# A change to a kernel

A Trainium2 kernel in Tile for eight cores. Each change is traced through the code before it is run; then its result is given, and at the end why.

## The inputs

From the reference program:

~~~python
kernel_name = 'mk_xattn_ffn_d1_seqx_r4_beda4d'
~~~

The reference program's inputs, by name, type and shape, before any split over the cores:

~~~text
x: bfloat16 [4, 512, 512]
ctx_1024: bfloat16 [4, 512, 256]
fside_BxSx2_0: bfloat16 [4, 512, 2]
L0_xattn_Wq: bfloat16 [512, 512]
L0_xattn_Wkv: bfloat16 [256, 1024]
L0_xattn_Wout: bfloat16 [512, 512]
L0_xattn_bout: bfloat16 [512]
L0_ffn_w1: bfloat16 [2048, 512]
L0_ffn_w2: bfloat16 [512, 2048]
L0_ffn_gamma: bfloat16 [512]
~~~

## The kernel

This version passes the check below.

~~~python
from contextlib import ExitStack
import ml_dtypes
import numpy as np
import concourse.bass as bass
import concourse.tile as tile
from concourse import mybir
from concourse.libnrt import PhysicalAddress, get_dma_mask_from_physical
F32 = mybir.dt.float32
F16 = mybir.dt.float16
BF = mybir.dt.bfloat16
ALU = mybir.AluOpType
ACT = mybir.ActivationFunctionType
AX = mybir.AxisListType
ENG = mybir.EngineType
MAGIC = 12582912.0
LIMIT = 240.0 * 240.0
GROUPS = [list(range(8))]
def input_shard_spec():
    b = ("core_a", "core_b")
    e = ("core_a", "core_b", "hbm")
    return {
        "x": (b, "hbm", None),
        "ctx_1024": (b, None, None),
        "fside_BxSx2_0": (b, None, None),
        "L0_ffn_w1": (e, None),
        "L0_ffn_w2": (None, e),
    }
def _consts():
    row = np.arange(128)
    bf = ml_dtypes.bfloat16
    f32c = np.zeros((128, 32), np.float32)
    f32c[:, 0:8] = np.tile(10000.0 ** (-np.arange(4) / 4.0) / (2 * np.pi), 2)[None, :]
    f32c[:, 8:12] = (row // 16 % 4)[:, None] == np.arange(4)[None, :]
    f32c[:, 12:20] = (row // 16)[:, None] == np.arange(8)[None, :]
    f32c[:, 20] = 1e-11
    sel = np.zeros((16, 2, 128), np.float32)
    d = row % 16
    sel[8 + d // 2, 0, row] = 1.0
    sel[d // 2, 1, row] = np.where(d % 2 == 0, -1.0, 1.0)
    return np.eye(128).astype(bf), f32c, sel.reshape(16, 256).astype(bf)
def kernel(tc, ins, outs):
    nc = tc.nc
    x, ctx, pos = ins["x"], ins["ctx_1024"], ins["fside_BxSx2_0"]
    Wq, Wkv, Wout = ins["L0_xattn_Wq"], ins["L0_xattn_Wkv"], ins["L0_xattn_Wout"]
    bout, w1, w2, gamma = ins["L0_xattn_bout"], ins["L0_ffn_w1"], ins["L0_ffn_w2"], ins["L0_ffn_gamma"]
    out = outs[0]
    identc, f32c, selc = _consts()
    seld = nc.inline_tensor(selc, name="selc")
    identd = nc.inline_tensor(identc, name="identc")
    f32d = nc.inline_tensor(f32c, name="f32c")
    V, P, S, T = nc.vector, nc.gpsimd, nc.scalar, nc.tensor
    with (
        tc.tile_pool(name="sb", bufs=1) as sb,
        tc.tile_pool(name="wk", bufs=2) as wk,
        tc.psum_pool(name="psq", bufs=2) as psq,
        tc.psum_pool(name="psu", bufs=1) as psu,
        tc.psum_pool(name="psm", bufs=1) as psm,
        ExitStack() as order_,
    ):
        every = {ENG.Activation, ENG.Pool, ENG.SP, ENG.DVE, ENG.PE}
        order_.enter_context(tc.manual_schedule(engines=every))
        def sbt(shape, dt, name):
            return sb.tile(shape, dt, name=name)
        once = {}
        def sb1(shape, dt, name):
            if name not in once:
                once[name] = sbt(shape, dt, name)
            return once[name]
        M = psm.tile([128, 512], F32, name="M")
        MK = [psm.tile([128, 512], F32, name=f"MK{i}") for i in range(2)]
        Ub = psu.tile([128, 512], F32, name="Ub")
        def mh(i, dt, n):
            return M[:, 256 * i : 256 * i + 256].bitcast(dt)[:, 0:n]
        ident = sbt([128, 128], BF, "ident")
        ident16 = sbt([128, 128], F16, "ident16")
        cst = sbt([128, 32], F32, "cst")
        sel = sbt([16, 256], BF, "sel")
        pos6 = sbt([128, 6, 2], BF, "pos6")
        xt = sbt([128, 2, 512], BF, "xt")
        ct = sbt([128, 4, 256], BF, "ct")
        wq = [sbt([128, 4, 256], BF, f"wq{i}") for i in range(2)]
        wk_ = [sbt([128, 2, 256], BF, f"wk_{i}") for i in range(2)]
        wv = sbt([128, 2, 512], BF, "wv")
        wo = sbt([128, 4, 512], BF, "wo")
        w1s = sbt([128, 2, 512], BF, "w1s")
        w2s = sbt([128, 4, 256], BF, "w2s")
        gam = sbt([128, 512], BF, "gam")
        bob = sbt([128, 512], BF, "bob")
        xb = sbt([128, 2, 512], BF, "xb")
        wkvv = Wkv.rearrange("(c p) f -> p c f", p=128)
        wqv = Wq.rearrange("(c p) f -> p c f", p=128)
        pid = S.partition_id()
        S.dma_start(out=pos6[:, 4:6, :], in_=pos[0, bass.ds((pid % 2) * 256, 256), :].rearrange("(p t) c -> p t c", t=2))
        D = nc.sync.dma_start
        D(out=xt[:], in_=x[0].rearrange("(p t) f -> p t f", t=2))
        D(out=cst[:], in_=f32d[:, :])
        D(out=pos6[:, 0:4, :], in_=pos[0].rearrange("(p t) c -> p t c", t=4))
        D(out=ct[:], in_=ctx[0].rearrange("(p t) f -> p t f", t=4))
        D(out=ident[:], in_=identd[:, :])
        D(out=sel[:], in_=seld[:, :])
        D(out=wk_[0][:], in_=wkvv[:, :, 0:256])
        D(out=wq[0][:], in_=wqv[:, :, 0:256])
        D(out=wv[:], in_=wkvv[:, :, 512:1024])
        D(out=wk_[1][:], in_=wkvv[:, :, 256:512])
        D(out=wq[1][:], in_=wqv[:, :, 256:512])
        D(out=w1s[:], in_=w1.rearrange("(c p) f -> p c f", p=128))
        D(out=w2s[:], in_=w2.rearrange("(c p) f -> p c f", p=128))
        D(out=wo[:], in_=Wout.rearrange("(c p) f -> p c f", p=128))
        D(out=bob[:], in_=bout[:].partition_broadcast(128))
        D(out=gam[:], in_=gamma[:].partition_broadcast(128))
        one = sbt([128, 1], F32, "one")
        junk = sbt([128, 512], BF, "junk")
        vaug = sbt([128, 4, 32, 18], BF, "vaug")
        onesf = sbt([128, 128], F32, "onesf")
        maskb = sbt([128, 8, 128], BF, "maskb")
        warm = sbt([128, 512], BF, "warm")
        V.memset(warm[:], 0.0)
        V.memset(one[:], 0.0)
        V.memset(vaug[:, :, :, 16], 1.0)
        V.memset(onesf[:], 1.0)
        S.activation(junk[:, 0:1], one[:], ACT.Sin)
        for _ in range(8):
            T.matmul(Ub[:], lhsT=warm[:, 0:128], rhs=warm[:], start=True, stop=True)
        st = sbt([128, 2, 6], F32, "st")
        mv = sbt([128, 2, 2], F32, "mv")
        I32 = mybir.dt.int32
        def rsqrt_steps(y, hv, var, eps):
            tmp = sb1([128, 2], F32, "rsqrt")[:, 0 : y.free_size()]
            yield V.tensor_scalar(hv, var, eps, 0.5, ALU.add, ALU.mult)
            yield V.tensor_scalar(y.bitcast(I32), hv.bitcast(I32), -0.5, float(0x5F3759DF - 2**22), ALU.mult, ALU.add)
            for _ in range(2):
                yield V.tensor_tensor(tmp, y, y, ALU.mult)
                yield V.tensor_tensor(tmp, tmp, hv, ALU.mult)
                yield V.scalar_tensor_tensor(y, tmp, 1.5, y, ALU.subtract, ALU.mult)
        def rsqrt(*a):
            for _ in rsqrt_steps(*a):
                pass
        hv = sbt([128, 2], F32, "hv")
        ys = sbt([128, 2], F32, "ys")
        xc = sbt([128, 2, 512], BF, "xc")
        for t in range(2):
            V.bn_stats(st[:, t, :], xt[:, t, :])
        for t in range(2):
            V.bn_aggr(mv[:, t, :], st[:, t, :])
        turns = sbt([128, 6, 2, 8], F32, "turns")
        rnd = sbt([128, 96], F32, "rnd")
        tab = sbt([128, 6, 16], BF, "tab")
        V.tensor_tensor(turns[:, :, 0, :].rearrange("p t (c j) -> p t c j", c=2), pos6[:].unsqueeze(3).to_broadcast([128, 6, 2, 4]),
                        cst[:, 0:8].rearrange("p (c j) -> p c j", c=2).unsqueeze(1).to_broadcast([128, 6, 2, 4]), ALU.mult)
        V.tensor_scalar(turns[:, :, 1, :], turns[:, :, 0, :], 0.25, None, ALU.add)
        tf = turns[:].rearrange("p t s d -> p (t s d)")
        V.tensor_scalar(rnd[:], tf, MAGIC, MAGIC, ALU.add, ALU.subtract)
        V.tensor_tensor(rnd[:], tf, rnd[:], ALU.subtract)
        rstd = rsqrt_steps(ys[:], hv[:], mv[:, :, 1], 1e-5)
        wks = [sbt([128, 2, 128], BF, "wks0")]
        wqs = [sbt([128, 4, 128], BF, "wqs0")]
        def swap(dst, src, g0, g1):
            a, b = 128 * (g0 % 2), 128 * (g0 % 2) + 128 * (g1 - g0)
            for i in range(2):
                P.tensor_copy(dst[g0 // 2][:, :, a + i : b : 2], src[g0 // 2][:, :, a + 1 - i : b : 2])
        kTa = sbt([128, 4, 512], BF, "kTa")
        qTa = sbt([128, 4, 256], BF, "qTa")
        qma = sbt([128, 32, 256], BF, "qma")
        kT = [kTa[:, g, :] for g in range(4)]
        qT = [qTa[:, g, :] for g in range(4)]
        qm = [qma[:, 8 * g : 8 * g + 8, :] for g in range(4)]
        def mul(nm, g, p, tb, s, n):
            hold[nm, g, s] = wk.tile([128, n], BF, name=f"m{nm}{s}")
            V.tensor_tensor(hold[nm, g, s][:], p, tb[:, s, :], ALU.mult)
        def kp(g, s):
            w = (wk_, wks)[s][g // 2]
            for c in range(2):
                T.matmul(MK[s][:], lhsT=w[:, c, 128 * (g % 2) : 128 * (g % 2) + 128], rhs=cT[:, c, :], start=c == 0, stop=c == 1)
        def km(g, s):
            mul("k", g, MK[s][:], tabk, s, 512)
        def ka(g):
            V.tensor_tensor(kT[g], hold["k", g, 0][:], hold["k", g, 1][:], ALU.add)
        def qp(g, s):
            w = (wq, wqs)[s][g // 2]
            for c in range(4):
                T.matmul(M[:, 256 * s : 256 * s + 256], lhsT=w[:, c, 128 * (g % 2) : 128 * (g % 2) + 128], rhs=xT[:, c, :], start=c == 0, stop=c == 3)
        def qm_(g, s):
            mul("q", g, M[:, 256 * s : 256 * s + 256], tabq, s, 256)
        def qa(g):
            V.tensor_tensor(qT[g], hold["q", g, 0][:], hold["q", g, 1][:], ALU.add)
        def mask(g, t, h0=0, h1=8, E=V):
            E.tensor_tensor(qm[g][:, h0:h1, 128 * t : 128 * t + 128],
                            qT[g][:, 128 * t : 128 * t + 128].unsqueeze(1).to_broadcast([128, h1 - h0, 128]), maskb[:, h0:h1, :], ALU.mult)
        hold, vps = {}, {}
        pairs = [i ^ 1 for i in range(32)]
        def kpc(g, c):
            T.matmul(MK[g % 2][:], lhsT=wk_[g // 2][:, c, 128 * (g % 2) : 128 * (g % 2) + 128], rhs=cT[:, c, :], start=c == 0, stop=c == 1)
        def qpc(g, c0, c1):
            for c in range(c0, c1):
                T.matmul(M[:, 0:256], lhsT=wq[g // 2][:, c, 128 * (g % 2) : 128 * (g % 2) + 128], rhs=xT[:, c, :], start=c == 0, stop=c == 3)
        def kmul(g, s):
            mul("k", g, MK[g % 2][:], tabk, s, 512)
        def qmul(g, s):
            mul("q", g, M[:, 0:256], tabq, s, 256)
        def shuf(nm, g, n):
            hold[nm, g, 2] = wk.tile([128, n], BF, name=f"m{nm}2")
            V.stream_shuffle(hold[nm, g, 2][:], hold[nm, g, 1][:], pairs)
        def sub(nm, g, dst):
            V.tensor_tensor(dst[g], hold[nm, g, 0][:], hold[nm, g, 2][:], ALU.subtract)
        def vp(t, a):
            for c in range(2):
                T.matmul(a, lhsT=cT[:, c, 128 * t : 128 * t + 128], rhs=wv[:, c, :], start=c == 0, stop=c == 1)
            vps[t] = a
        def vev(t, E):
            E(vaug[:, t, :, 0:16], vps[t].rearrange("p (h d) -> p h d", d=16))
        Lt, Pt, U = {}, {}, {}
        order = [(0, 0), (1, 0), (0, 1), (1, 1), (0, 2), (0, 3), (1, 2), (1, 3)]
        steps = [(t, g, kt) for t, g in order for kt in range(4)]
        def qk(s):
            t, g, kt = steps[s]
            L = psq.tile([128, 2, 512], F32, name="L")
            for i in range(2):
                T.matmul(L[:, i, :], lhsT=kT[g][:, 128 * kt : 128 * kt + 128],
                         rhs=qm[g][:, 4 * i : 4 * i + 4, 128 * t : 128 * t + 128], start=True, stop=True)
            Lt[s] = L
        def ex(s):
            p = wk.tile([128, 8, 128], BF, name="Pt", bufs=3)
            S.activation(p[:].rearrange("p h q -> p (h q)"), Lt[s][:].rearrange("p a b -> p (a b)"), ACT.Exp, scale=0.25)
            Pt[s] = p
        def av(s):
            t, g, kt = steps[s]
            if kt == 0:
                i = s // 4 % 2
                U[t, g] = Ub[:, 136 * i : 136 * i + 136].rearrange("p (h d) -> p h d", d=17)
            for h in range(8):
                T.matmul(U[t, g][:, h, :], lhsT=Pt[s][:, h, :], rhs=vaug[:, kt, 8 * g + h, 0:17],
                         start=(kt == 0 and h == 0), stop=kt == 3, skip_group_check=True)
        an = sbt([128, 2, 512], BF, "an")
        aT = sbt([128, 4, 256], BF, "aT")
        def norm(t, g):
            u = U[t, g]
            rc = wk.tile([128, 8], F32, name="rc")
            V.reciprocal(rc[:], u[:, :, 16])
            V.tensor_tensor(an[:, t, 128 * g : 128 * g + 128].rearrange("p (h d) -> p h d", d=16), u[:, :, 0:16],
                            rc[:].unsqueeze(2).to_broadcast([128, 8, 16]), ALU.mult)
        def atr(t, g0, g1):
            if (t, g0) == (1, 3):
                pt = Ub[:, 272:336].bitcast(BF).rearrange("p (g q) -> p g q", g=1)
            else:
                pt = mh(1, BF, 128 * (g1 - g0)).rearrange("p (g q) -> p g q", q=128)
            for g in range(g0, g1):
                T.transpose(pt[:, g - g0, :], an[:, t, 128 * g : 128 * g + 128], ident[:])
            hold["a"] = pt
        def aev(t, g0, g1):
            V.tensor_copy(aT[:, g0:g1, 128 * t : 128 * t + 128], hold["a"])
        blk = sbt([128, 8], BF, "blk")
        sqk = sbt([128, 4, 512], BF, "sqk")
        sqq = sbt([128, 4, 256], BF, "sqq")
        flag = sbt([1, 1], mybir.dt.int32, "flag")
        def sq(g):
            P.tensor_tensor(sqk[:, g, :], kT[g], kT[g], ALU.mult)
            P.tensor_tensor(sqq[:, g, :], qT[g], qT[g], ALU.mult)
        mx = sbt([128, 2], BF, "mx")
        mx2 = sbt([1, 2], F32, "mx2")
        def bound(i):
            if i == 0:
                for g in range(4):
                    for t in range(6):
                        src = sqk[:, g, 128 * t : 128 * t + 128] if t < 4 else sqq[:, g, 128 * (t - 4) : 128 * (t - 3)]
                        o = 32 * t + 8 * g
                        T.matmul(M[:, o : o + 8], lhsT=src, rhs=blk[:], start=True, stop=True)
            elif i == 1:
                V.tensor_reduce(mx[:, 0:1], M[:, 0:128], AX.X, ALU.max)
                V.tensor_reduce(mx[:, 1:2], M[:, 128:192], AX.X, ALU.max)
            elif i == 2:
                pt = mh(0, BF, 256)
                for j in range(2):
                    T.transpose(pt[0:1, 128 * j : 128 * j + 128], mx[:, j : j + 1], ident[:])
            else:
                V.tensor_reduce(mx2[:], mh(0, BF, 256)[0:1, :].rearrange("p (j q) -> p j q", j=2), AX.X, ALU.max)
                V.tensor_scalar(flag[:], mx2[:, 0:1], mx2[:, 1:2], LIMIT, ALU.mult, ALU.is_le)
        def with_max():
            fq = wk.tile([128, 256], BF, name="fq")
            fk = wk.tile([128, 512], BF, name="fk")
            fv = wk.tile([128, 4, 16], BF, name="fv")
            with tc.For_i(0, 32, 1) as h:
                V.tensor_copy(fq[:], qma[:, bass.ds(h, 1), :].rearrange("p o q -> p (o q)"))
                V.tensor_copy(fk[:], kTa[:, bass.ds(h // 8, 1), :].rearrange("p o k -> p (o k)"))
                V.tensor_copy(fv[:], vaug[:, :, bass.ds(h, 1), 0:16].rearrange("p k o d -> p k (o d)"))
                for t in range(2):
                    l = psq.tile([128, 512], F32, name="fl", tag="L")
                    T.matmul(l[:], lhsT=fq[:, 128 * t : 128 * t + 128], rhs=fk[:], start=True, stop=True)
                    nm = wk.tile([128, 1], F32, name="fnm")
                    sm = wk.tile([128, 1], F32, name="fsm")
                    rs = wk.tile([128, 1], F32, name="frs")
                    V.tensor_reduce(nm[:], l[:], AX.X, ALU.max)
                    V.tensor_scalar(nm[:], nm[:], -0.25, None, ALU.mult)
                    p = wk.tile([128, 512], BF, name="fp")
                    pT = wk.tile([128, 512], BF, name="fpT")
                    S.activation(p[:], l[:], ACT.Exp, bias=nm[:], scale=0.25, accum_out=sm[:])
                    pt = psq.tile([128, 512], BF, name="fpt", tag="L")
                    for k in range(4):
                        T.transpose(pt[:, 128 * k : 128 * k + 128], p[:, 128 * k : 128 * k + 128], ident[:])
                    V.tensor_copy(pT[:], pt[:])
                    u = M[:, 0:16]
                    for k in range(4):
                        T.matmul(u, lhsT=pT[:, 128 * k : 128 * k + 128], rhs=fv[:, k, :], start=k == 0, stop=k == 3)
                    V.reciprocal(rs[:], sm[:])
                    V.tensor_scalar(an[:, t, bass.ds(h * 16, 16)], u, rs[:], None, ALU.mult)
        W = {}
        ab = sbt([128, 2], F32, "ab")
        def wsum(i):
            w = (w1s if i == 0 else w2s)[:].rearrange("p a b -> p (a b)")
            V.tensor_reduce(ab[:, i : i + 1], w, AX.X, ALU.add, apply_absolute_value=True)
        def wgather():
            aball = sbt([128, 8, 2], F32, "aball")
            with tc.collective(replica_groups=GROUPS, shared_outs=[aball[:]], sems=1) as cc:
                (recv,) = cc.sems
                inc = cc.remote_dma_broadcast_einops(aball[:], ab[:], remote_sem=recv, repeat="R p f -> S p R f")
                cc.wait_inc(recv, inc, acquire=[aball[:]])
            W["aball"] = aball
        mean = sbt([128, 2], F32, "mean")
        mean127 = sbt([128, 2], F32, "mean127")
        sc = sbt([128, 2], F32, "sc")
        lim = sbt([128, 2, 2], F32, "lim")
        part = sbt([128, 2], F32, "part")
        def wpart():
            V.tensor_reduce(part[:], W["aball"][:].rearrange("p r f -> p f r"), AX.X, ALU.add)
        def wtot():
            T.matmul(M[:, 0:2], lhsT=onesf[:], rhs=part[:], start=True, stop=True)
        def wscale():
            V.tensor_scalar(mean[:], M[:, 0:2], 1.0 / (2048 * 512), 1e-5, ALU.mult, ALU.max)
            V.reciprocal(sc[:], mean[:])
            for j, f in enumerate((1.25, -1.25)):
                V.tensor_scalar(lim[:, j, :], mean[:], f, None, ALU.mult)
            V.tensor_scalar(mean127[:], mean[:], 1.0 / 127.0, None, ALU.mult)
        def wclip(i):
            w = (w1s if i == 0 else w2s)[:].rearrange("p a b -> p (a b)")
            W["c", i] = wk.tile([128, 1024], BF, name="wc", bufs=1)
            V.tensor_scalar(W["c", i][:], w, lim[:, 0, i : i + 1], lim[:, 1, i : i + 1], ALU.min, ALU.max)
        def wround(i):
            W["r", i] = wk.tile([128, 1024], F16, name="wr")
            V.tensor_scalar(W["r", i][:], W["c", i][:], sc[:, i : i + 1], 1536.0, ALU.mult, ALU.add)
            W["t", i] = sbt([128, 1024], BF, f"wt{i}")
        def wtr(i, h):
            pt = MK[h][:].bitcast(F16)[:, 0:512]
            r = W["r", i]
            for j in range(4):
                if i == 0:
                    c, o = 2 * h + j // 2, j % 2
                    src = r[:, 512 * o + 128 * c : 512 * o + 128 * c + 128]
                else:
                    src = r[:, 256 * j + 128 * h : 256 * j + 128 * h + 128]
                T.transpose(pt[:, 128 * j : 128 * j + 128], src, ident16[:])
        def wev(i, h):
            pt = MK[h][:].bitcast(F16)[:, 0:512]
            V.tensor_scalar(W["t", i][:, 512 * h : 512 * h + 512], pt, 1536.0, None, ALU.subtract)
        def wsend(i):
            ev = sbt([128, 8, 1024], BF, f"wt{i}all")
            with tc.collective(replica_groups=GROUPS, shared_outs=[ev[:]], sems=1) as cc:
                (recv,) = cc.sems
                inc = cc.remote_dma_broadcast_einops(ev[:], W["t", i][:], remote_sem=recv, repeat="R p f -> S p R f")
                cc.wait_inc(recv, inc, acquire=[ev[:]])
            W["all", i] = ev
        y2 = [sbt([128, 512], BF, f"y2{t}") for t in range(2)]
        F = {}
        def wouta(t):
            a = MK[t][:]
            T.matmul(a[:], lhsT=ident[:], rhs=xb[:, t, :], start=True, stop=False)
            F["y1p", t] = a
        def woutb(t, g):
            T.matmul(F["y1p", t][:], lhsT=aT[:, g, 128 * t : 128 * t + 128], rhs=wo[:, g, :], start=False, stop=g == 3 or (t, g) == (1, 2), skip_group_check=(t, g) == (1, 3))
        def ln2a(t):
            a = F["y1p", t]
            F["y1", t] = sb1([128, 512], F32, f"y1_{t}")
            s6 = sb1([128, 6], F32, f"s6{t}")
            m2 = sb1([128, 2], F32, f"m2v{t}")
            lv = sb1([128, 1], F32, f"lv{t}")
            sinv = sb1([128, 1], F32, f"sinv{t}")
            V.bn_stats(s6[:], a[:])
            V.bn_aggr(m2[:], s6[:])
            F["ln", t] = m2, lv, sinv
        def ln2s(t):
            m2, lv, sinv = F["ln", t]
            S.activation(lv[:], m2[:, 1:2], ACT.Ln, bias=cst[:, 20:21], scale=1.0 + 1e-6)
            S.activation(sinv[:], lv[:], ACT.Exp, scale=-0.5)
        def ln2g(t):
            a, m2 = F["y1p", t], F["ln", t][0]
            gz = sb1([128, 512], F32, f"gz{t}")
            am = sb1([128, 1], F32, f"am{t}")
            V.scalar_tensor_tensor(gz[:], a[:], m2[:, 0:1], gam[:], ALU.subtract, ALU.mult)
            V.tensor_reduce(am[:], gz[:], AX.X, ALU.max, apply_absolute_value=True)
            F["gz", t] = gz, am
        def ln2r(t):
            (gz, am), sinv = F["gz", t], F["ln", t][2]
            A = sb1([128, 1], F32, f"A{t}")
            rA = sb1([128, 1], F32, f"rA{t}")
            dq = sb1([128, 1], F32, f"dq{t}")
            V.tensor_scalar(A[:], am[:], sinv[:], 1e-5, ALU.mult, ALU.max)
            V.reciprocal(rA[:], A[:])
            V.scalar_tensor_tensor(rA[:], rA[:], 127.0, sinv[:], ALU.mult, ALU.mult)
            F["A", t] = A, rA, dq
        def ln2q(t):
            gz, (A, rA, dq) = F["gz", t][0], F["A", t]
            zq = sb1([128, 512], F16, f"zq{t}")
            V.tensor_scalar(zq[:], gz[:], rA[:], 1536.0, ALU.mult, ALU.add)
            V.tensor_scalar(dq[:], A[:], mean127[:, 0:1], None, ALU.mult)
            F["zq", t], F["dq", t] = zq, dq
        def y1keep(t):
            S.copy(F["y1", t][:], F["y1p", t])
        def ztr(t):
            F["zp", t] = mh(1, F16, 512).rearrange("p (c q) -> p c q", c=4)
            for c in range(4):
                T.transpose(F["zp", t][:, c, :], F["zq", t][:, 128 * c : 128 * c + 128], ident16[:])
        def zev(t):
            zT = sb1([128, 4, 128], BF, f"zT{t}")
            V.tensor_scalar(zT[:], F["zp", t], 1536.0, None, ALU.subtract)
            F["zT", t] = zT
            F["hh", t] = sb1([128, 2048], BF, f"hh{t}")
            F["hm", t] = sb1([128, 4], F32, f"hm{t}")
            F["hq", t] = sb1([128, 2048], F16, f"hq{t}")
            F["hT", t] = sb1([128, 16, 128], BF, f"hT{t}")
        def ffn1(t, b):
            w1v = W["all", 0][:].rearrange("p r (c o) -> p r c o", c=4)
            if b % 2 == 0:
                F["hp", t, b // 2] = psq.tile([128, 2, 512], F32, name="hp", tag="L")
            for c in range(4):
                T.matmul(F["hp", t, b // 2][:, b % 2, :], lhsT=F["zT", t][:, c, :], rhs=w1v[:, 2 * b : 2 * b + 2, c, :], start=c == 0, stop=c == 3)
        def hpiece(t, b):
            return F["hh", t][:, 512 * b : 512 * b + 512]
        def gelu(t, b):
            S.activation(hpiece(t, b), F["hp", t, b // 2][:, b % 2, :], ACT.Gelu, scale=F["dq", t][:])
        def hred(t, i):
            V.tensor_reduce(F["hm", t][:, i : i + 1], hpiece(t, i), AX.X, ALU.max, apply_absolute_value=True)
        def hscale(t):
            hm = F["hm", t]
            A2 = sbt([128, 1], F32, f"A2{t}")
            rA2 = sbt([128, 1], F32, f"rA2{t}")
            dq2 = sbt([128, 1], F32, f"dq2{t}")
            V.tensor_reduce(A2[:], hm[:], AX.X, ALU.max)
            V.tensor_scalar(A2[:], A2[:], 1.0 / 127.0, 1e-5 / 127.0, ALU.mult, ALU.max)
            V.reciprocal(rA2[:], A2[:])
            for b in range(4):
                V.tensor_scalar(F["hq", t][:, 512 * b : 512 * b + 512], hpiece(t, b), rA2[:], 1536.0, ALU.mult, ALU.add)
            V.tensor_scalar(dq2[:], A2[:], mean[:, 1:2], None, ALU.mult)
            F["dq2", t] = dq2
        def htr(t, j):
            pt = F["pth", t, j] = MK[j][:].bitcast(F16).rearrange("p (c q) -> p c q", q=128)
            for c in range(8):
                o = 128 * (8 * j + c)
                T.transpose(pt[:, c, :], F["hq", t][:, o : o + 128], ident16[:])
        def hev(t, j, c0=0, c1=8):
            src, dst = F["pth", t, j][:, c0:c1, :], F["hT", t][:, 8 * j + c0 : 8 * j + c1, :]
            if j == 0:
                S.activation(dst, src, ACT.Copy, bias=-1536.0)
            else:
                V.tensor_scalar(dst, src, 1536.0, None, ALU.subtract)
        def ffn2(acc, t, c0, c1, lo=0, hi=512):
            w2v = W["all", 1][:].rearrange("p r (c o) -> p r c o", c=2)
            for i in range(c0, c1):
                c = (i + 8) % 16
                T.matmul(acc, lhsT=F["hT", t][:, c, :], rhs=w2v[:, c // 2, c % 2, lo:hi], start=i == 0, stop=i == 15)
        def yout(acc, t, lo=0, hi=512):
            V.scalar_tensor_tensor(y2[t][:, lo:hi], acc, F["dq2", t][:], F["y1", t][:, lo:hi], ALU.mult, ALU.add)
        pieces = [(0, 0, 256), (0, 256, 512), (1, 0, 256), (1, 256, 512)]
        gall = [sbt([128, 8, hi - lo], BF, f"gall{i}") for i, (t, lo, hi) in enumerate(pieces)]
        def to_rank0(arm):
            base = arm.logical - arm.logical % 8
            pas = [p for p in map(PhysicalAddress.from_phys, range(arm.pa.phys // 8 * 8, arm.pa.phys // 8 * 8 + 8))]
            rank = {p.to_logical() - base: p for p in pas}
            return arm.logical % 8, rank, lambda r: get_dma_mask_from_physical(rank[r].phys, rank[0].phys)
        ov = out[:].flatten_outer_dims().rearrange("(r p t) f -> p r t f", r=8, t=2)
        def send(cc, i):
            t, lo, hi = pieces[i]
            whole, slot, src = gall[i][:], lambda r: gall[i][:, r, :], y2[t][:, lo:hi]
            for arm in tc.SwitchCoreId([ENG.Pool], n=128):
                me, rank, mask = to_rank0(arm)
                if me == 0:
                    cc.wait_entry_barrier(synchronizes=[whole])
                    cc.wait_inc(cc.sems[i], sum(mask(r).bit_count() for r in range(1, 8)), acquire=[whole])
                else:
                    cc.remote_dma(slot(me), src, remote_sem=cc.sems[i], pid=rank[0].pnc, routing_id=rank[0].rid, dma_engine_mask=mask(me))
        vc = V.tensor_copy
        P.memset(gall[0][:], 0.0)
        P.tensor_copy(maskb[:], cst[:, 12:20].unsqueeze(2).to_broadcast([128, 8, 128]))
        swap(wks, wk_, 0, 1)
        swap(wqs, wq, 0, 1)
        for t in range(2):
            P.tensor_tensor(xb[:, t, :], xt[:, t, :], bob[:], ALU.add)
        cT = sbt([128, 2, 512], BF, "cT")
        xT = sbt([128, 4, 256], BF, "xT")
        tabT = sbt([16, 6, 128], BF, "tabT")
        tabk = sbt([128, 2, 512], BF, "tabk")
        tabq = sbt([128, 2, 256], BF, "tabq")
        tabr = sbt([128, 2, 16], BF, "tabr")
        ptk = psq.tile([128, 2, 512], F32, name="ptab", tag="L")
        pc = psq.tile([128, 2, 512], F32, name="ptc", tag="L")
        px = Ub[:].bitcast(BF).rearrange("p (t c q) -> p t c q", t=2, c=4)
        pcb = pc[:].bitcast(BF)
        ptt = M[:].bitcast(BF)[0:16, 0:768].rearrange("p (t k) -> p t k", t=6)
        ptq = pc[:, :, 256:512]
        S.activation(tab[:].rearrange("p t d -> p (t d)"), rnd[:], ACT.Sin, scale=2 * np.pi)
        for c in range(2):
            for t in range(4):
                T.transpose(pcb[:, c, 128 * t : 128 * t + 128], ct[:, t, 128 * c : 128 * c + 128], ident[:])
        for t in range(4):
            T.transpose(ptt[:, t, :], tab[:, t, :], ident[:])
        S.copy(tabT[:, 0:4, :], ptt[:, 0:4, :])
        for c in range(2):
            vc(cT[:, c, :], pcb[:, c, 0:512])
            next(rstd)
        for t in range(2):
            V.tensor_scalar(xc[:, t, :], xt[:, t, :], mv[:, t, 0:1], None, ALU.subtract)
            next(rstd)
        kp(0, 0)
        for s in range(2):
            T.matmul(ptk[:, s, :], lhsT=sel[:, 128 * s : 128 * s + 128], rhs=tabT[:, 0:4, :], start=True, stop=True)
        for s in range(2):
            S.copy(tabk[:, s, :], ptk[:, s, :])
        for t in range(2):
            for c in range(4):
                T.transpose(px[:, t, c, :], xc[:, t, 128 * c : 128 * c + 128], ident[:])
        for _ in rstd:
            pass
        for t in range(2):
            V.tensor_scalar(tabr[:, t, :], tab[:, 4 + t, :], ys[:, t : t + 1], None, ALU.mult)
        kp(0, 1)
        for t in range(2):
            T.transpose(ptt[:, 4 + t, :], tabr[:, t, :], ident[:])
        vc(xT[:, :, 0:128], px[:, 0])
        vc(xT[:, :, 128:256], px[:, 1])
        S.copy(tabT[:, 4:6, :], ptt[:, 4:6, :])
        va = psq.tile([128, 2, 512], F32, name="va", tag="L")
        vp(0, va[:, 0, :])
        km(0, 0)
        km(0, 1)
        for s in range(2):
            T.matmul(ptq[:, s, :], lhsT=sel[:, 128 * s : 128 * s + 128], rhs=tabT[:, 4:6, :], start=True, stop=True)
        qp(0, 0)
        qp(0, 1)
        vp(1, va[:, 1, :])
        S.copy(tabq[:], ptq)
        S.preload_act_table_set("natural_log_exp_and_others")
        ka(0)
        for s in range(2):
            qm_(0, s)
        qa(0)
        mask(0, 0, 0, 4)
        mask(0, 0, 4, 8)
        for t in range(2):
            vp(2 + t, MK[t][:])
            vev(t, S.copy)
        qk(0)
        qk(1)
        qpc(1, 0, 4)
        vev(2, vc)
        mask(0, 1)
        vev(3, vc)
        V.tensor_copy(blk[:], cst[:, 12:20])
        V.tensor_copy(ident16[:], ident[:])
        def chain(g, k, q, m0, m1):
            return [*((k + c, L(kpc, g, c)) for c in range(2)), (k + 2, L(kmul, g, 0)), (k + 2, L(kmul, g, 1)), (k + 3, L(shuf, "k", g, 512)), (k + 3, L(sub, "k", g, kT)),
                    (q, L(qpc, g, 0, 2)), (q + 1, L(qpc, g, 2, 4)), (q + 2, L(qmul, g, 0)), (q + 2, L(qmul, g, 1)), (q + 3, L(shuf, "q", g, 256)), (q + 3, L(sub, "q", g, qT)),
                    (m0, L(mask, g, 0)), (m1, L(mask, g, 1)), (m1, L(sq, g))]
        L = lambda f, *a: (lambda: f(*a))
        work = [
            (0, L(kpc, 1, 0)), (0, L(qmul, 1, 0)), (0, L(qmul, 1, 1)), (0, L(shuf, "q", 1, 256)), (0, L(sub, "q", 1, qT)),
            (1, L(kpc, 1, 1)), (1, L(kmul, 1, 0)), (1, L(kmul, 1, 1)), (2, L(shuf, "k", 1, 512)), (2, L(sub, "k", 1, kT)),
            (3, L(mask, 1, 0)), (4, L(mask, 1, 1)), (4, L(sq, 0)), (4, L(sq, 1)),
            *((s, L(norm, *order[s // 4 - 1])) for s in range(4, 32, 4)),
            (3, L(wsum, 0)), (4, L(wsum, 1)), (4, wgather),
            *chain(2, 4, 6, 9, 12),
            *chain(3, 8, 10, 13, 16),
            (8, wpart), (8, wtot), (8, wscale),
            (11, L(wclip, 0)), (12, L(wround, 0)), (13, L(wclip, 1)), (14, L(wround, 1)),
            (14, L(wtr, 0, 0)), (15, L(wtr, 0, 1)), (15, L(wev, 0, 0)), (16, L(wev, 0, 1)), (16, L(wsend, 0)),
            (17, L(wtr, 1, 0)), (18, L(wtr, 1, 1)), (18, L(wev, 1, 0)), (19, L(wev, 1, 1)), (19, L(wsend, 1)),
            (20, L(bound, 0)), (21, L(bound, 1)), (21, L(bound, 2)), (22, L(bound, 3)),
            (21, L(atr, 0, 0, 3)), (21, L(aev, 0, 0, 3)), (22, L(wouta, 0)), (23, L(woutb, 0, 0)), (24, L(woutb, 0, 1)), (24, L(woutb, 0, 2)),
            (25, L(atr, 0, 3, 4)), (25, L(aev, 0, 3, 4)), (26, L(woutb, 0, 3)), (26, L(atr, 1, 0, 2)), (27, L(aev, 1, 0, 2)),
            (27, L(ln2a, 0)), (28, L(wouta, 1)), (28, L(ln2g, 0)), (29, L(woutb, 1, 0)), (29, L(atr, 1, 2, 3)), (30, L(aev, 1, 2, 3)),
            (30, L(woutb, 1, 1)), (31, L(woutb, 1, 2)), (31, L(ln2r, 0)),
        ]
        for s in range(32):
            if s == 31:
                ln2s(0)
            ex(s)
            if s + 2 < 32:
                qk(s + 2)
            av(s)
            for at, f in work:
                if at == s:
                    f()
        for g_ in gall[1:]:
            P.memset(g_[:], 0.0)
        norm(1, 3)
        ln2q(0)
        safe = nc.values_load(flag[:], min_val=0, max_val=1)
        with tc.If(safe == 0, preferred_fallthrough_block=False):
            with_max()
            for t in range(2):
                atr(t, 0, 3 + (t == 0))
                aev(t, 0, 3 + (t == 0))
                wouta(t)
                for g in range(3 + (t == 0)):
                    woutb(t, g)
            ln2a(0)
            ln2s(0)
            ln2g(0)
            ln2r(0)
            ln2q(0)
        y1keep(0)
        ztr(0)
        zev(0)
        with tc.collective(replica_groups=GROUPS, shared_outs=[g_[:] for g_ in gall], sems=4) as cc:
            atr(1, 3, 4)
            aev(1, 3, 4)
            woutb(1, 3)
            ln2a(1)
            ln2s(1)
            y1keep(1)
            S.activation(junk[:, 0:1], one[:], ACT.Gelu)
            for b in range(4):
                ffn1(0, b)
            for b in range(4):
                gelu(0, b)
            ln2g(1)
            ln2r(1)
            ln2q(1)
            ztr(1)
            hred(0, 0)
            zev(1)
            for b in range(1, 4):
                hred(0, b)
            hscale(0)
            for j in range(2):
                for b in range(2 * j, 2 * j + 2):
                    ffn1(1, b)
                for b in range(2 * j, 2 * j + 2):
                    gelu(1, b)
            for b in range(3):
                hred(1, b)
            for j in (1, 0):
                htr(0, j)
            hev(0, 1, 0, 4)
            hev(0, 1, 4, 8)
            hev(0, 0, 0, 4)
            hev(0, 0, 4, 8)
            hred(1, 3)
            hscale(1)
            ffn2(Ub[:], 0, 0, 16)
            yout(Ub[:], 0)
            send(cc, 0)
            send(cc, 1)
            for j in (1, 0):
                htr(1, j)
            hev(1, 1, 0, 4)
            hev(1, 1, 4, 8)
            hev(1, 0, 0, 4)
            hev(1, 0, 4, 8)
            acc = [M[:, 0:256], psq.tile([128, 256], F32, name="acc", tag="L")[:]]
            for h in range(2):
                ffn2(acc[h], 1, 0, 16, 256 * h, 256 * h + 256)
                yout(acc[h], 1, 256 * h, 256 * h + 256)
                send(cc, 2 + h)
        for i, (t, lo, hi) in enumerate(pieces):
            if lo == 0 and t == 0:
                D(out=ov[:, 0, 0], in_=y2[0][:])
            elif t == 1:
                D(out=ov[:, 0, 1, lo:hi], in_=y2[1][:, lo:hi])
            D(out=ov[:, 1:8, t, lo:hi], in_=gall[i][:, 1:8])
~~~

## The check

Each version is built for the chip and then run in the instruction-level simulator with its race detector on. The run must end, and the outputs must be finite and agree with the reference within bounds. A version can fail by a data race, a semaphore race, a deadlock, NaN or inf, wrong values, a read of memory that it has not written, or a refusal by the build. The simulator fills memory that was never written with NaN and refuses most reads of bytes that still belong to an earlier tile. Tile gives a tile its slot at its first write; tiles of one tag take their slots in the order in which the code first writes them, while other ready work may be reordered; a deadlock over slots is found when the kernel is built.

## Change 1, to the kernel above

~~~diff
--- before.py
+++ after.py
@@ -109,6 +109,7 @@
         D(out=bob[:], in_=bout[:].partition_broadcast(128))
         D(out=gam[:], in_=gamma[:].partition_broadcast(128))
         one = sbt([128, 1], F32, "one")
+        blk = sbt([128, 8], BF, "blk")
         junk = sbt([128, 512], BF, "junk")
         vaug = sbt([128, 4, 32, 18], BF, "vaug")
         onesf = sbt([128, 128], F32, "onesf")
@@ -248,7 +249,6 @@
             hold["a"] = pt
         def aev(t, g0, g1):
             V.tensor_copy(aT[:, g0:g1, 128 * t : 128 * t + 128], hold["a"])
-        blk = sbt([128, 8], BF, "blk")
         sqk = sbt([128, 4, 512], BF, "sqk")
         sqq = sbt([128, 4, 256], BF, "sqq")
         flag = sbt([1, 1], mybir.dt.int32, "flag")
@@ -331,8 +331,8 @@
             V.tensor_scalar(mean127[:], mean[:], 1.0 / 127.0, None, ALU.mult)
         def wclip(i):
             w = (w1s if i == 0 else w2s)[:].rearrange("p a b -> p (a b)")
-            W["c", i] = wk.tile([128, 1024], BF, name="wc", bufs=1)
-            V.tensor_scalar(W["c", i][:], w, lim[:, 0, i : i + 1], lim[:, 1, i : i + 1], ALU.min, ALU.max)
+            W["c", i] = wk.tile([128, 1024], BF, name="wc")
+            P.tensor_scalar(W["c", i][:], w, lim[:, 0, i : i + 1], lim[:, 1, i : i + 1], ALU.min, ALU.max)
         def wround(i):
             W["r", i] = wk.tile([128, 1024], F16, name="wr")
             V.tensor_scalar(W["r", i][:], W["c", i][:], sc[:, i : i + 1], 1536.0, ALU.mult, ALU.add)
@@ -476,10 +476,11 @@
                 else:
                     cc.remote_dma(slot(me), src, remote_sem=cc.sems[i], pid=rank[0].pnc, routing_id=rank[0].rid, dma_engine_mask=mask(me))
         vc = V.tensor_copy
-        P.memset(gall[0][:], 0.0)
         P.tensor_copy(maskb[:], cst[:, 12:20].unsqueeze(2).to_broadcast([128, 8, 128]))
         swap(wks, wk_, 0, 1)
         swap(wqs, wq, 0, 1)
+        P.tensor_copy(blk[:], cst[:, 12:20])
+        P.tensor_copy(ident16[:], ident[:])
         for t in range(2):
             P.tensor_tensor(xb[:, t, :], xt[:, t, :], bob[:], ALU.add)
         cT = sbt([128, 2, 512], BF, "cT")
@@ -547,30 +548,27 @@
             vev(t, S.copy)
         qk(0)
         qk(1)
+        for t in range(2, 4):
+            vev(t, S.copy)
         qpc(1, 0, 4)
-        vev(2, vc)
         mask(0, 1)
-        vev(3, vc)
-        V.tensor_copy(blk[:], cst[:, 12:20])
-        V.tensor_copy(ident16[:], ident[:])
-        def chain(g, k, q, m0, m1):
+        def chain(g, k, q, m0, m1, E):
             return [*((k + c, L(kpc, g, c)) for c in range(2)), (k + 2, L(kmul, g, 0)), (k + 2, L(kmul, g, 1)), (k + 3, L(shuf, "k", g, 512)), (k + 3, L(sub, "k", g, kT)),
                     (q, L(qpc, g, 0, 2)), (q + 1, L(qpc, g, 2, 4)), (q + 2, L(qmul, g, 0)), (q + 2, L(qmul, g, 1)), (q + 3, L(shuf, "q", g, 256)), (q + 3, L(sub, "q", g, qT)),
-                    (m0, L(mask, g, 0)), (m1, L(mask, g, 1)), (m1, L(sq, g))]
+                    (m0, L(mask, g, 0)), (m1, L(mask, g, 1, 0, 8, E)), (m1, L(sq, g))]
         L = lambda f, *a: (lambda: f(*a))
         work = [
+            *((s, L(norm, *order[s // 4 - 1])) for s in range(4, 32, 4)),
             (0, L(kpc, 1, 0)), (0, L(qmul, 1, 0)), (0, L(qmul, 1, 1)), (0, L(shuf, "q", 1, 256)), (0, L(sub, "q", 1, qT)),
             (1, L(kpc, 1, 1)), (1, L(kmul, 1, 0)), (1, L(kmul, 1, 1)), (2, L(shuf, "k", 1, 512)), (2, L(sub, "k", 1, kT)),
-            (3, L(mask, 1, 0)), (4, L(mask, 1, 1)), (4, L(sq, 0)), (4, L(sq, 1)),
-            *((s, L(norm, *order[s // 4 - 1])) for s in range(4, 32, 4)),
-            (3, L(wsum, 0)), (4, L(wsum, 1)), (4, wgather),
-            *chain(2, 4, 6, 9, 12),
-            *chain(3, 8, 10, 13, 16),
-            (8, wpart), (8, wtot), (8, wscale),
-            (11, L(wclip, 0)), (12, L(wround, 0)), (13, L(wclip, 1)), (14, L(wround, 1)),
-            (14, L(wtr, 0, 0)), (15, L(wtr, 0, 1)), (15, L(wev, 0, 0)), (16, L(wev, 0, 1)), (16, L(wsend, 0)),
-            (17, L(wtr, 1, 0)), (18, L(wtr, 1, 1)), (18, L(wev, 1, 0)), (19, L(wev, 1, 1)), (19, L(wsend, 1)),
-            (20, L(bound, 0)), (21, L(bound, 1)), (21, L(bound, 2)), (22, L(bound, 3)),
+            (3, L(mask, 1, 0)), (4, L(sq, 0)), (4, L(sq, 1)),
+            (4, L(wsum, 0)), (5, L(wsum, 1)), (5, wgather), (6, L(mask, 1, 1)),
+            *chain(2, 4, 6, 10, 11, P),
+            (12, wpart), (14, wtot), (14, wscale), (14, L(wclip, 0)), (14, L(wclip, 1)), (15, L(wround, 0)), (16, L(wround, 1)),
+            *chain(3, 9, 11, 14, 17, P),
+            (17, L(wtr, 0, 0)), (18, L(wtr, 0, 1)), (18, L(wev, 0, 0)), (19, L(wev, 0, 1)), (19, L(wsend, 0)),
+            (19, L(wtr, 1, 0)), (20, L(wtr, 1, 1)), (20, L(wev, 1, 0)), (21, L(wev, 1, 1)), (21, L(wsend, 1)),
+            (24, L(bound, 0)), (25, L(bound, 1)), (26, L(bound, 2)), (27, L(bound, 3)),
             (21, L(atr, 0, 0, 3)), (21, L(aev, 0, 0, 3)), (22, L(wouta, 0)), (23, L(woutb, 0, 0)), (24, L(woutb, 0, 1)), (24, L(woutb, 0, 2)),
             (25, L(atr, 0, 3, 4)), (25, L(aev, 0, 3, 4)), (26, L(woutb, 0, 3)), (26, L(atr, 1, 0, 2)), (27, L(aev, 1, 0, 2)),
             (27, L(ln2a, 0)), (28, L(wouta, 1)), (28, L(ln2g, 0)), (29, L(woutb, 1, 0)), (29, L(atr, 1, 2, 3)), (30, L(aev, 1, 2, 3)),
@@ -586,7 +584,7 @@
             for at, f in work:
                 if at == s:
                     f()
-        for g_ in gall[1:]:
+        for g_ in gall:
             P.memset(g_[:], 0.0)
         norm(1, 3)
         ln2q(0)
~~~

### Trace

1. Hunks in order.
   - `blk` is allocated earlier in `sb`; same shape, same pool.
   - `wclip` drops `bufs=1`, so tag `wc` has the pool's 2 slots, and the op moves from Vector to GpSimd. It touches `w1s`, `w2s`, `lim` and `wc`.
   - The memset of `gall[0]` leaves the head of the GpSimd stream. Copies into `blk` and `ident16` enter GpSimd after the swaps, and their Vector forms go.
   - `vev(2)` and `vev(3)` move from Vector to Scalar, before `qpc(1, 0, 4)`; they read `MK[0]` and `MK[1]`.
   - `chain` takes `E`, and the t=1 mask of groups 2 and 3 runs on GpSimd.
   - The `work` table has new step numbers and `norm` comes first; this touches `M`, `MK[0]`, `MK[1]`, `qma`, `kTa` and the collectives.
   - The late memset loop covers all of `gall`.

2. `blk` and `ident16`. Does any reader come before the new writers? `P.tensor_copy(blk[:], cst[:, 12:20])` and `P.tensor_copy(ident16[:], ident[:])` stand before the whole loop. `cst` and `ident` are filled by DMAs issued at the top. All operands are in SBUF, which GpSimd may use; only PSUM is barred to it by the Trainium skill (PSUM page). Closed.

3. `wc` slots. At step 14 `wclip(0)` and `wclip(1)` are both issued, and `wround(0)` first reads at step 15. One slot would make the second write wait for a read that stands later in the program. Is one slot still in force? The new line is `wk.tile([128, 1024], BF, name="wc")` in a pool with `bufs=2`. Two tiles take two slots, and no third `wc` is made. Closed.

4. Space for the extra 2048 bytes per partition.
   - Inputs and weights: about 25,760 bytes.
   - `one` through `warm`: 9,236. Statistics, `xc`, angle tables and swapped weights: about 4,600.
   - `kTa`, `qTa`, `qma`: 22,528. `an`, `aT`, `sqk`, `sqq`: 10,240.
   - `wt0`, `wt1` and the two gathered copies: 36,864.
   - `y2`, `y1`, `gz`, `zq`, `zT`, `hh`, `hq`, `hT`: about 36,864.
   - `gall`: 16,384. `cT` through `tabr`: 8,768.
   - `wk`: `mk` 6,144, `mq` 3,072, `Pt` 6,144, `wr` 4,096, `wc` 4,096, fallback tiles about 7,400, `rc` 64, in all about 31,000.
   - The sum is about 202,200 to 205,000, plus under 2,000 for padding of small tiles. The Trainium skill (SBUF page) gives about 208 KiB usable, 212,992 bytes. It fits by more than 5 KiB.

5. GpSimd operands. `wclip` has a bf16 input, a bf16 output and two fp32 `[128, 1]` scalars from `lim`, all in SBUF. The mask reads `qT` and `maskb` and writes `qma`, all in SBUF and all starting at partition 0. `lim` is written by `wscale`, listed before `wclip` in the same step-14 row. No PSUM operand reaches GpSimd, and `wround` stays on Vector. The Trainium skill does not bar either op on GpSimd.

6. `vev(2)` and `vev(3)` on Scalar. Could `MK[1]` be overwritten before it is read? `vp(3)` fills `MK[1]`; `vev(3, S.copy)` is traced before the loop. The next writer is `kpc(1, 0)` at step 0, later in program order, so Tile tracks write-after-read. `vaug` for kt=2 is first read by `av(2)`. `Copy` is in every table set, so the preloaded set serves. Closed.

7. Masks and keys against `qk`. `qk(s+2)` is traced at step s before that step's work, so a late mask would be read unwritten.
   - Group 1, t=0: `qk(8)` at step 6; `mask(1,0)` at 3; `sub` of `kT[1]` at 2.
   - Group 1, t=1: `qk(12)` at step 10; `mask(1,1)` at 6.
   - Group 2, t=0: `qk(16)` at 14; k side 4, 5, 6, 7; q side 6, 7, 8, 9; mask at 10.
   - Group 3, t=0: `qk(20)` at 18; k side 9 to 12; q side 11 to 14; mask at 14, listed after `sub`.
   - Group 2, t=1: `qk(24)` at 22; mask at 11. Group 3, t=1: `qk(28)` at 26; mask at 17.
   
   Every writer precedes its reader. The call `L(mask, g, 1, 0, 8, E)` fits `mask(g, t, h0, h1, E)`.

8. `M` between the chains and `wtot`. Is a projection still open when `wtot` writes `M[:, 0:2]` with `start=True`? `qpc(3, 0, 2)` is at 11, `qpc(3, 2, 4)` at 12, and both `qmul(3)` reads at 13. `wtot` is at 14 and `wscale` reads right after. For group 2 the accumulation opens at 6, ends at 7 and is read at 8. No other TensorE write to `M` falls between 6 and 7 or between 11 and 12. Had `wtot` landed at 12, it would have cleared the bits inside the bank; at 14 no group is open. Closed.

9. `MK[0]` and `MK[1]`. Group 2 uses `MK[0]` at 4 to 6; group 3 uses `MK[1]` at 9 to 11; group 1 uses `MK[1]` at 0 and 1. `wtr(0,0)` writes `MK[0]` at 17 and `wev(0,0)` reads at 18; `wtr(0,1)` writes at 18 and is read at 19. `wtr(1,0)` at 19 follows the read at 18; `wtr(1,1)` at 20 follows the read at 19. `wev(1,0)` at 20 precedes `wouta(0)` at 22. Closed.

10. `bound` beside the `an` transposes. `bound(0)` writes columns 0 to 191 of `M` at 24, and `bound(1)` reads them at 25 before `atr(0, 3, 4)` writes from column 256. `bound(2)` writes `mh(0, BF, 256)`, columns 0 to 127, at 26; `atr(1, 0, 2)` then writes columns 256 to 383; `bound(3)` reads at 27, then `aev(1, 0, 2)`. Does the clearing of bits hurt? The Trainium skill (PSUM page) says only bits are cleared, not data, and nothing accumulates here. Engine crossings on the one tile `M` are ordered by Tile's bank tracking. `hold["a"]` is consumed by its own `aev` before the next `atr`. `flag` is ready at 27, before `nc.values_load`. `sqk` and `sqq` of group 3 come at 17.

11. `norm` moved to the front. At s=4 it reads the `Ub` half that `av(0..3)` filled, and `av(8)`, which reuses it, comes later. `atr(0,0,3)` at 21 needs `norm(0,2)` at 20; `atr(0,3,4)` at 25 needs `norm(0,3)` at 24; `atr(1,2,3)` at 29 needs `norm(1,2)` at 28. Closed.

12. Collectives and the GpSimd stream. Could GpSimd wait on work held up behind itself? `wgather` at 5 needs Vector's `wsum` at 4 and 5. After it come mask and `sq` of group 2 at 11, `wclip` at 14, group 3 at 17, `wsend` at 19 and 21. Each waits only on earlier program steps, and all cores follow the same order, so no cycle forms. `wpart` at 12 follows `wgather`; `ffn1` follows both sends.

13. `gall[0]`. Its memset is now with the others, before the collective that names all of `gall` in `shared_outs`. The receiver side keeps `cc.wait_entry_barrier(synchronizes=[whole])`. Nothing touches `gall[0]` earlier. Is there a late clear over arrived data? The memset precedes the collective's entry, exactly where those of `gall[1:]` stand. Closed.

14. Weighing. No fault was met. The riskiest new access is the pair of `wclip` writes at step 14 ahead of `wround(0)`; the line `wk.tile([128, 1024], BF, name="wc")` with two slots closes it. The remaining doubt is GpSimd's acceptance of the two-scalar `tensor_scalar`. The forecast is that the version passes.

Verdict before the run: it passes the check (chance of passing: 88 in 100).

### Result

The version passed the check.

## Why change 1 passed

A near version produced NaN or inf:

~~~text
concourse.bass_interp.WorkerFailure: Worker process crashed during simulation: 1 (exit code 1), 2 (exit code 1), 3 (exit code 1), 4 (exit code 1), 5 (exit code 1), 6 (exit code 1), 7 (exit code 1), 8 (exit code 1)
Worker 1 raised bass_rust.NonfiniteError: dt.float32@L_679_set:[[1024, 128], [1, 1024]]_acted has 912 nonfinite elements, 0.69580078125%
(The other workers' errors are in this exception's `raised`, and on stderr.)
~~~

From that version to this one:

~~~diff
--- before.py
+++ after.py
@@ -565,8 +565,8 @@
             (4, L(wsum, 0)), (5, L(wsum, 1)), (5, wgather), (6, L(mask, 1, 1)),
             *chain(2, 4, 6, 10, 11, P),
-            (11, wpart), (13, wtot), (13, wscale), (13, L(wclip, 0)), (13, L(wclip, 1)), (14, L(wround, 0)), (15, L(wround, 1)),
+            (12, wpart), (14, wtot), (14, wscale), (14, L(wclip, 0)), (14, L(wclip, 1)), (15, L(wround, 0)), (16, L(wround, 1)),
             *chain(3, 9, 11, 14, 17, P),
-            (16, L(wtr, 0, 0)), (17, L(wtr, 0, 1)), (17, L(wev, 0, 0)), (18, L(wev, 0, 1)), (18, L(wsend, 0)),
-            (18, L(wtr, 1, 0)), (19, L(wtr, 1, 1)), (19, L(wev, 1, 0)), (20, L(wev, 1, 1)), (20, L(wsend, 1)),
+            (17, L(wtr, 0, 0)), (18, L(wtr, 0, 1)), (18, L(wev, 0, 0)), (19, L(wev, 0, 1)), (19, L(wsend, 0)),
+            (19, L(wtr, 1, 0)), (20, L(wtr, 1, 1)), (20, L(wev, 1, 0)), (21, L(wev, 1, 1)), (21, L(wsend, 1)),
             (24, L(bound, 0)), (25, L(bound, 1)), (26, L(bound, 2)), (27, L(bound, 3)),
             (21, L(atr, 0, 0, 3)), (21, L(aev, 0, 0, 3)), (22, L(wouta, 0)), (23, L(woutb, 0, 0)), (24, L(woutb, 0, 1)), (24, L(woutb, 0, 2)),
@@ -585,4 +585,6 @@
                 if at == s:
                     f()
+        for g_ in gall:
+            P.memset(g_[:], 0.0)
         norm(1, 3)
         ln2q(0)
~~~

The most fragile place is the shared PSUM tile `M`. `qpc(3, ...)` accumulates the group 3 queries into `M[:, 0:256]` at steps 11 and 12, and `qmul(3, 0)` and `qmul(3, 1)` read them at 13. `wtot` writes `M[:, 0:2]` with `start=True`. In `work` its line stands before `*chain(3, 9, 11, 14, 17, P)`, so within one step it is issued first.

The near version had `(13, wtot)`: two query columns were replaced by whole-matrix sums of absolute weights just before `qmul` read them. Tile orders those accesses faithfully, so no race arises; the values are simply wrong. Here `(14, wtot)` puts the write after both reads. The later `shuf` and `sub` read SBUF copies, and `wscale` evacuates at once.

The message fits: `L_679`, after its activation, has 912 nonfinite of 1024 × 128 = 131,072 elements, 0.6958%. Two spoiled queries reach 2 × 8 heads × 128 keys = 2,048 elements of one such tile; large positive logits overflow `ACT.Exp`, large negative ones do not. The message names no group; by the code only the `(0, 3)` steps, 20 to 23, read those two queries of group 3. The other differing lines do not reach an `L` tile. The added memset loop is a separate repair: the near version clears `gall` nowhere, so on every core but rank 0 the closing DMAs from `gall[i][:, 1:8]` would read memory never written. The rule, a PSUM result must be read before its columns are rewritten, comes from the code.

The trace in hindsight. The forecast was right. Step 8 decided it: the `qmul(3, ...)` reads at 13 come before `wtot` at 14. It tested a landing at 12, which would indeed fall inside the open accumulation, but not 13, where list order alone spoils the read.

Step 4 is false in its entry for `y2` through `hT`: "about 36,864" is 38,912 bytes (2,048 + 4,096 + 4,096 + 2,048 + 2,048 + 3 × 8,192). The listed parts then total about 204,300, still inside its stated range, and with its padding allowance over 5 KiB remains. Step 14 calls the `wclip` pair "the riskiest new access"; the near run shows `wtot` on `M` was riskier.

The pass settles the open doubt about the two-scalar `tensor_scalar` on GpSimd for this check; the chip is not run.

To carry over. When a work table is re-timed, check each writer of a shared PSUM tile against the last read of the previous result, including the list order inside one step: a write issued first in that step destroys the value without any race.
